# A change to a kernel

A Trainium2 kernel in Tile for eight cores. Each change is traced through the code before it is run; then its result is given, and at the end why.

## The inputs

From the reference program:

~~~python
kernel_name = 'mk_adaln_d1_jaxref_r8_9634cd'
~~~

The reference program's inputs, by name, type and shape, before any split over the cores:

~~~text
L0_attn_hidden_states: bfloat16 [4, 256, 256]
L0_attn_Wq: bfloat16 [256, 2048]
L0_attn_Wk: bfloat16 [256, 2048]
L0_attn_Wv: bfloat16 [256, 2048]
L0_attn_Wo: bfloat16 [2048, 256]
L0_ffn_w_gate: bfloat16 [1024, 256]
L0_ffn_w_up: bfloat16 [1024, 256]
L0_ffn_w_down: bfloat16 [256, 1024]
L0_c: bfloat16 [4, 256]
L0_wmod: bfloat16 [256, 1536]
~~~

## The kernel

This version passes the check below.

~~~python
import concourse.bass as bass
from concourse import mybir
from concourse.libnrt import (
    TRN2_NUM_CORES_PER_NODE,
    PhysicalAddress,
    get_dma_mask_from_physical,
    logical_to_physical_core_id,
)
BF = mybir.dt.bfloat16
F32 = mybir.dt.float32
U32 = mybir.dt.uint32
ALU = mybir.AluOpType
ACTF = mybir.ActivationFunctionType
AX = mybir.AxisListType
NEG = -1.0e30
ROOT_SCALE = 128.0 ** -0.25
EPS = 1e-5
ARMS = 4 * TRN2_NUM_CORES_PER_NODE
def input_shard_spec():
    pair = ("core_a", "core_b")
    return {
        "L0_attn_hidden_states": (pair, None, None),
        "L0_c": (pair, None),
        "L0_attn_Wq": (None, "hbm"),
        "L0_attn_Wk": (None, "hbm"),
        "L0_attn_Wv": (None, "hbm"),
        "L0_attn_Wo": ("hbm", None),
        "L0_ffn_w_gate": (pair + ("hbm",), None),
        "L0_ffn_w_up": (pair + ("hbm",), None),
        "L0_ffn_w_down": (None, pair + ("hbm",)),
    }
WARM, KEEP = 6, 4
ORDER = """Bp2 Bp3 Be2D Bp1 Be3D Bp0 Be1D Sp01 Be0A Bp5 X001 Bp6 X101 E001 Sp00 E101 Be6D Bp4 Be5A Mp X100 Be4A R01 Sp10
X000 Vp3 E100 Mr Ms N001D X110 Xo E000 Bp7 Mg Ve3A Sp02 R00 N101D N000G Gp Be7D E110 Vp2 Ge N100G X002 Sp03 X102
Ve2A Fp H3 X103 Tp00 E002 Fe Vp0 H1 E102 Te00 Vp1 E103 H5 X003 Sp12 R02 Ve0A X010 Sp11 N102G X012 Tp01 E003 X011
Fs H2 Ve1A R03 Te01 E010 N002G N103D Op00 N003D Op01 E011 X111 H7 Tp03 Oe00D Oe01A Tp02 Te03 E111 H0 Wp00 Te02
Wp01 E012 R11 H4 Op03 X112 Sp13 R10 Oe03A Op02 N110D N011G E112 N010D Wp03 X013 Tp10 Oe02A N111G R12 X113 E013
Wp02 Te10 N012G E113 Tp11 Pa Op10 N112G Te11 Oe10A R13 N013D Ps Op11 H6 N113D Tp12 Oe11A Tp13 Te12 Wp10 Te13
Wp11 Op12 Op13 Oe12A Oe13A Wp12 Rw rp Wp13 Rp D"""
def kernel(tc, ins, outs):
    nc = tc.nc
    x, c = ins["L0_attn_hidden_states"], ins["L0_c"]
    wq, wk, wv, wo = (ins["L0_attn_W" + k] for k in "qkvo")
    wg, wu, wd, wmod = ins["L0_ffn_w_gate"], ins["L0_ffn_w_up"], ins["L0_ffn_w_down"], ins["L0_wmod"]
    out = outs[0]
    PE, ACT, DVE, POOL = (mybir.EngineType.PE, mybir.EngineType.Activation, mybir.EngineType.DVE,
                          mybir.EngineType.Pool)
    with (
        tc.sbuf_pool(name="sb", bufs=1) as sb,
        tc.sbuf_pool(name="wk", bufs=8) as wkp,
        tc.psum_pool(name="ps3", bufs=3) as ps3,
        tc.psum_pool(name="ps", bufs=2) as ps,
        tc.psum_pool(name="ps1", bufs=1) as ps1,
    ):
        def psum(tag, shape, dt=F32):
            pool = {"acc": ps1, "proj": ps3}.get(tag, ps)
            return pool.tile(shape, dt, tag=tag, name=tag)
        xt = sb.tile([128, 2, 256], BF, name="xt")
        nc.sync.dma_start(out=xt[:], in_=x[:, :, :].rearrange("b (t p) d -> p (b t) d", p=128))
        cT = sb.tile([128, 2, 1], BF, name="cT")
        with nc.allow_non_contiguous_dma(reason="tiny"):
            nc.scalar.dma_start(out=cT[:], in_=c[:, :].rearrange("b (k p) -> p k b", p=128))
        nc.scalar.preload_act_table_set("natural_log_exp_and_others")
        wm = sb.tile([128, 2, 1536], BF, name="wm")
        wmv = wmod[:, :].rearrange("(k p) f -> p k f", p=128)
        wqs = sb.tile([128, 2, 1024], BF, name="wqs")
        wks = sb.tile([128, 2, 1024], BF, name="wks")
        wvs = sb.tile([128, 2, 1024], BF, name="wvs")
        wos = sb.tile([128, 8, 256], BF, name="wos")
        wgn = sb.tile([128, 256], BF, name="wgn")
        wun = sb.tile([128, 256], BF, name="wun")
        wdn = sb.tile([128, 2, 128], BF, name="wdn")
        def load_w(dst, src, hh):
            s = slice(512 * hh, 512 * hh + 512)
            nc.sync.dma_start(out=dst[:, :, s], in_=src[:, s].rearrange("(k p) f -> p k f", p=128))
        nc.sync.dma_start(out=wm[:, :, 0:512], in_=wmv[:, :, 0:512])
        load_w(wks, wk, 0)
        load_w(wqs, wq, 0)
        load_w(wvs, wv, 0)
        load_w(wks, wk, 1)
        load_w(wqs, wq, 1)
        nc.sync.dma_start(out=wm[:, :, 512:1536], in_=wmv[:, :, 512:1536])
        load_w(wvs, wv, 1)
        nc.sync.dma_start(out=wos[:], in_=wo[:, :].rearrange("(h p) f -> p h f", p=128))
        nc.sync.dma_start(out=wgn[:], in_=wg[:, :])
        nc.sync.dma_start(out=wun[:], in_=wu[:, :])
        nc.sync.dma_start(out=wdn[:], in_=wd[:, :].rearrange("(k p) f -> p k f", p=128))
        zer = sb.tile([128, 512], BF, name="zer")
        epst = sb.tile([128, 1], F32, name="epst")
        ident = sb.tile([128, 128], BF, name="ident")
        every = sb.tile([128, 8, 256], BF, name="every")
        part = sb.tile([128, 256], BF, name="part")
        recv = sb.tile([128, 8, 256], BF, name="recv")
        fin = sb.tile([128, 256], BF, name="fin")
        wmine = sb.tile([128, 768], BF, name="wmine")
        wall = sb.tile([128, 8, 768], BF, name="wall")
        st = sb.tile([128, 2, 6], F32, name="st")
        mv = sb.tile([128, 2, 2], F32, name="mv")
        rs = sb.tile([128, 2], F32, name="rs")
        xh = sb.tile([128, 2, 256], BF, name="xh")
        with tc.manual_schedule(engines={POOL}):
            nc.gpsimd.memset(ident[:].bitcast(U32), 0)
            nc.gpsimd.affine_select(out=ident[:], in_=ident[:], pattern=[[-1, 128]], compare_op=ALU.not_equal,
                                    fill=1.0, base=0, channel_multiplier=1)
            pid_p = nc.gpsimd.partition_id()
            half_p = nc.gpsimd.snap(pid_p % 2)
            nc.gpsimd.memset(every[:].rearrange("p r d -> p (r d)").bitcast(U32), 0)
        def ln_rstd(out, var, nm):
            lv = sb.tile([128, var.shape[1]], F32, name=nm)
            nc.scalar.activation(lv[:], var, ACTF.Ln, bias=epst[:])
            nc.scalar.activation(out, lv[:], ACTF.Exp, scale=-0.5)
        es = sb.tile([128, 2], F32, name="es")
        sl = sb.tile([128, 2], F32, name="sl")
        shl = sb.tile([128, 2, 2], BF, name="shl")
        def mod_matmuls(j0, n):
            mp = psum("pt", [128, n, 2])
            for j in range(n):
                for k in range(2):
                    nc.tensor.matmul(mp[:, j, :], wm[:, k, 128 * (j0 + j):128 * (j0 + j) + 128], shl[:, k, :],
                                     start=(k == 0), stop=(k == 1))
            return mp
        def modulate(dst, tps, m):
            nc.vector.tensor_scalar(dst[:, 0, :], tps[0][:], m[:, 2:3], m[:, 0:1], ALU.mult, ALU.add)
            nc.scalar.activation(dst[:, 1, :], tps[1][:], ACTF.Identity, bias=m[:, 1:2], scale=m[:, 3:4])
        with tc.collective(replica_groups=[list(range(8))], shared_outs=[wall[:], recv[:], every[:]], sems=3) as cc:
            hT = sb.tile([128, 2, 256], BF, name="hT")
            m1 = sb.tile([128, 4], F32, name="m1")
            warm = psum("s", [128, 512])
            with tc.manual_schedule(engines={PE, DVE}):
                nc.vector.memset(zer[:].bitcast(U32), 0)
                nc.vector.memset(epst[:], EPS)
                pid = nc.vector.partition_id()
                half = nc.vector.snap(pid % 2)
                half_t = nc.tensor.snap(nc.tensor.partition_id() % 2)
                own_t = nc.tensor.snap(half_t * 128)
                oth_t = nc.tensor.snap(128 - half_t * 128)
                peer = nc.vector.snap(nc.s_assert_within(
                    pid + 1 - half * 2, 0, 7,
                    skip_runtime_bounds_check_because="p^1 of a core index below 8 is below 8") * 256)
                for _ in range(WARM):
                    nc.tensor.matmul(warm[:], zer[:, 0:128], zer[:], start=True, stop=True)
                for t in range(2):
                    nc.vector.bn_stats(st[:, t, :], xt[:, t, :])
                nc.scalar.activation(es[:], cT[:, :, 0], ACTF.Exp, scale=-1.0)
                nc.vector.tensor_scalar(es[:], es[:], 1.0, None, ALU.add)
                nc.vector.bn_aggr(mv[:, 0, :], st[:, 0, :])
                nc.vector.reciprocal(es[:], es[:])
                nc.vector.bn_aggr(mv[:, 1, :], st[:, 1, :])
                ln_rstd(rs[:], mv[:, :, 1], "lv1")
                nc.vector.tensor_mul(sl[:], es[:], cT[:, :, 0])
                nc.vector.tensor_scalar(xh[:, 0, :], xt[:, 0, :], mv[:, 0, 0:1], None, ALU.subtract)
                nc.vector.tensor_copy(shl[:, :, 0], sl[:])
                nc.vector.tensor_scalar(xh[:, 1, :], xt[:, 1, :], mv[:, 1, 0:1], None, ALU.subtract)
                nc.vector.tensor_sub(shl[:, :, 1], sl[:], shl[:, :, 0])
                mp = mod_matmuls(0, 4)
                dg = sb.tile([128, 2, 128], BF, name="dg")
                for t in range(2):
                    nc.vector.tensor_scalar(dg[:, t, :], ident[:], rs[:, t:t + 1], None, ALU.mult)
                tps = []
                for k in range(2):
                    tp = psum("proj", [128, 256])
                    for t, at in ((0, oth_t), (1, own_t)):
                        nc.tensor.matmul(tp[:, bass.ds(at, 128)], xh[:, t, 128 * k:128 * k + 128], dg[:, t, :],
                                         start=True, stop=True)
                    tps.append(tp)
                nc.vector.tensor_reduce(m1[:], mp[:], AX.X, ALU.add)
                nc.vector.tensor_scalar(m1[:, 2:4], m1[:, 2:4], 1.0, None, ALU.add)
                modulate(hT, tps, m1)
            mask = sb.tile([128, 2, 256], BF, name="mask")
            maskq = sb.tile([128, 2, 256], BF, name="maskq")
            nc.gpsimd.memset(mask[:].rearrange("p a b -> p (a b)").bitcast(U32), 0)
            for t in range(2):
                m = mask[:, t, :]
                nc.gpsimd.affine_select(out=m, in_=m, pattern=[[-1, 256]], compare_op=ALU.is_ge, fill=NEG,
                                        base=31 + 128 * t, channel_multiplier=1)
                nc.gpsimd.affine_select(out=m, in_=m, pattern=[[1, 256]], compare_op=ALU.is_ge, fill=NEG,
                                        base=31 - 128 * t, channel_multiplier=-1)
                nc.gpsimd.memset(mask[:, t, 0:16], 0.0)
            nc.gpsimd.memset(mask[0:16, 0, :], 0.0)
            mflat = mask[:].rearrange("p a b -> p (a b)")
            for i in range(2):
                for j in range(2):
                    a0 = 256 * (1 - i) + 128 * (1 - j)
                    a1 = 256 * i + 128 * j
                    nc.gpsimd.tensor_copy(maskq[:, i, 128 * j:128 * j + 128],
                                          mflat[:, bass.ds(half_p * (a1 - a0) + a0, 128)])
            x_own = sb.tile([128, 256], BF, name="x_own")
            nc.gpsimd.tensor_copy(x_own[:], xt[:].rearrange("p t d -> p (t d)")[:, bass.ds(half_p * 256, 256)])
            qk = sb.tile([128, 8, 512], BF, name="qk")
            v = sb.tile([128, 2, 1024], BF, name="v")
            wog = sb.tile([128, 8, 256], BF, name="wog")
            wdg = sb.tile([128, 8, 256], BF, name="wdg")
            st_s, st_P, st_pT, st_oT = {}, {}, {}, {}
            acc = {}
            tiles = {}
            def evac(engine, dst, src, scale=None):
                if engine == "A":
                    if scale is None:
                        nc.scalar.copy(dst, src)
                    else:
                        nc.scalar.activation(dst, src, ACTF.Copy, scale=scale)
                elif scale is None:
                    nc.vector.tensor_copy(dst, src)
                else:
                    nc.vector.tensor_scalar(dst, src, scale, None, ALU.mult)
            def Bp(h):
                p = tiles["B", h] = psum("proj", [128, 512])
                cols = slice(128 * h, 128 * h + 128)
                for w, dst in ((wks, p[:, 256:512]), (wqs, p[:, 0:256])):
                    for k in range(2):
                        nc.tensor.matmul(dst, w[:, k, cols], hT[:, k, :], start=(k == 0), stop=(k == 1))
            def Be(h, engine):
                evac(engine, qk[:, h, :], tiles["B", h][:], ROOT_SCALE)
            def Vp(i):
                hh, t = divmod(i, 2)
                p = tiles["V", i] = psum("proj", [128, 512])
                for k in range(2):
                    nc.tensor.matmul(p[:], hT[:, k, 128 * t:128 * t + 128], wvs[:, k, 512 * hh:512 * hh + 512],
                                     start=(k == 0), stop=(k == 1))
            def Ve(i, engine):
                hh, t = divmod(i, 2)
                evac(engine, v[:, t, 512 * hh:512 * hh + 512], tiles["V", i][:])
            def Sp(ph, q):
                s = tiles["S", ph, q] = psum("s", [128, 2, 256])
                for j in range(2):
                    h = 2 * q + j
                    nc.tensor.matmul(s[:, j, :], qk[:, h, 128 * ph:128 * ph + 128], qk[:, h, 256:512],
                                     start=True, stop=True)
                for nm, shape, dt in (("nm", [128, 2], F32), ("sm", [128, 2], F32), ("ri", [128, 2], F32),
                                      ("P", [128, 2, 256], BF), ("Pn", [128, 2, 256], BF)):
                    tiles[nm, ph, q] = wkp.tile(shape, dt, name=nm)
            def X(j, ph, q):
                s = tiles["S", ph, q]
                nc.vector.tensor_tensor_reduce(s[:, j, :], s[:, j, :], maskq[:, ph, :], -1.0, 3.0e38,
                                               ALU.add, ALU.min, tiles["nm", ph, q][:, j:j + 1])
            def E(j, ph, q):
                nc.scalar.activation(tiles["P", ph, q][:, j, :], tiles["S", ph, q][:, j, :], ACTF.Exp,
                                     bias=tiles["nm", ph, q][:, j:j + 1], scale=-1.0,
                                     accum_out=tiles["sm", ph, q][:, j:j + 1])
            def R(ph, q):
                nc.vector.reciprocal(tiles["ri", ph, q][:], tiles["sm", ph, q][:])
            def N(j, ph, q, engine):
                P, Pn, ri = (tiles[nm, ph, q] for nm in ("P", "Pn", "ri"))
                if engine == "G":
                    nc.gpsimd.tensor_tensor(Pn[:, j, :], P[:, j, :], ri[:, j:j + 1].to_broadcast([128, 256]), ALU.mult)
                else:
                    nc.vector.tensor_scalar(Pn[:, j, :], P[:, j, :], ri[:, j:j + 1], None, ALU.mult)
            def Tp(ph, q):
                tp = tiles["T", ph, q] = psum("pt", [128, 2, 2, 128], BF)
                for j in range(2):
                    for k in range(2):
                        nc.tensor.transpose(tp[:, j, k, :], tiles["Pn", ph, q][:, j, 128 * k:128 * k + 128], ident[:])
            def Te(ph, q):
                pT = tiles["pT", ph, q] = wkp.tile([128, 2, 2, 128], BF, name="pT")
                nc.vector.tensor_copy(pT[:].bitcast(U32), tiles["T", ph, q][:].bitcast(U32))
            def Op(ph, q):
                o = tiles["O", ph, q] = psum("proj", [128, 2, 128])
                for j in range(2):
                    h = 2 * q + j
                    for k in range(2):
                        nc.tensor.matmul(o[:, j, :], v[:, k, 128 * h:128 * h + 128], tiles["pT", ph, q][:, j, k, :],
                                         start=(k == 0), stop=(k == 1))
            def Oe(ph, q, engine):
                oT = tiles["oT", ph, q] = wkp.tile([128, 2, 128], BF, name="oT")
                evac(engine, oT[:], tiles["O", ph, q][:])
            def Xo():
                acc[1] = psum("proj", [128, 1, 256])
                nc.tensor.matmul(acc[1][:, 0, :], ident[:], x_own[:], start=True, stop=False, skip_group_check=True)
            def Wp(ph, q, first=False, last=False):
                if ph == 0 and first:
                    acc[0] = psum("acc", [128, 1, 256])
                w = wog if ph else wos
                for j in range(2):
                    nc.tensor.matmul(acc[ph][:, 0, :], tiles["oT", ph, q][:, j, :], w[:, 2 * q + j, :],
                                     start=(ph == 0 and first and j == 0), stop=(last and j == 1),
                                     skip_group_check=True)
            def Pa():
                nc.vector.tensor_tensor(part[:], acc[0][:, 0, :], grow[:, 0:256], ALU.mult)
            def Ps():
                sent["part"] = cc.remote_dma_broadcast_einops(recv[:], part[:], remote_sem=cc.sems[1],
                                                              repeat="R p f -> S p R f")
            sent = {}
            msc = sb.tile([128, 4], F32, name="msc")
            grow = sb.tile([128, 512], BF, name="grow")
            gc = sb.tile([128, 2, 2, 1], BF, name="gc")
            m2 = sb.tile([128, 8], F32, name="m2")
            def Mp():
                tiles["M"] = mod_matmuls(4, 8)
            def Mr():
                nc.vector.tensor_reduce(m2[:], tiles["M"][:], AX.X, ALU.add)
            def Mg():
                g_in = m2[:].rearrange("p (a b) -> p a b", b=2)[:, 0:4:3, :]
                gt = sb.tile([128, 2, 2], F32, name="gt")
                gs = sb.tile([128, 2, 2], F32, name="gs")
                nc.vector.tensor_scalar(gt[:], g_in, 0.25, -0.25, ALU.max, ALU.add)
                nc.vector.tensor_scalar(gs[:], g_in, 0.0, 0.5, ALU.is_ge, ALU.mult)
                nc.vector.tensor_add(gt[:], gt[:], gs[:])
                nc.vector.scalar_tensor_tensor(gc[:, :, :, 0], g_in, -0.25, gt[:], ALU.min, ALU.add)
            def Ms():
                nc.gpsimd.tensor_copy(msc[:, 0:2], m2[:, 2:4])
                nc.gpsimd.tensor_scalar(msc[:, 2:4], m2[:, 4:6], 1.0, None, ALU.add)
            def Gp():
                gp = tiles["G"] = psum("pt", [128, 512])
                for i in range(4):
                    nc.tensor.matmul(gp[:, 128 * i:128 * i + 128], gc[:, i // 2, i % 2, :].to_broadcast([128, 128]),
                                     ident[:], start=True, stop=True)
            def Ge():
                nc.scalar.copy(grow[:], tiles["G"][:])
            def H(h):
                nc.gpsimd.tensor_tensor(wog[:, h, :], wos[:, h, :], grow[:, 0:256], ALU.mult)
            def Rw():
                cc.wait_inc(cc.sems[1], sent["part"], acquire=[recv[:]])
            def rp():
                tiles["rp"] = sb.tile([128, 256], BF, name="rp")
                nc.vector.tensor_copy(tiles["rp"][:], recv[:].rearrange("p r d -> p (r d)")[:, bass.ds(peer, 256)])
            def Rp(last=False):
                nc.tensor.matmul(acc[1][:, 0, :], ident[:], tiles["rp"][:], start=False, stop=last,
                                 skip_group_check=True)
            def Fp():
                tp = tiles["F"] = psum("pt", [128, 768], BF)
                for i, (src, k) in enumerate(((wgn, 0), (wgn, 1), (wun, 0), (wun, 1))):
                    nc.tensor.transpose(tp[:, 128 * i:128 * i + 128], src[:, 128 * k:128 * k + 128], ident[:])
                for k in range(2):
                    nc.tensor.transpose(tp[:, 512 + 128 * k:640 + 128 * k], wdn[:, k, :], ident[:])
            def Fe():
                nc.vector.tensor_copy(wmine[:].bitcast(U32), tiles["F"][:].bitcast(U32))
            def Fs():
                sent["w"] = cc.remote_dma_broadcast_einops(wall[:], wmine[:], remote_sem=cc.sems[0],
                                                           repeat="R p f -> S p R f")
            def D():
                cc.wait_inc(cc.sems[0], sent["w"], acquire=[wall[:]])
                for r in range(4):
                    nc.gpsimd.tensor_tensor(wdg[:, 2 * r:2 * r + 2, :], wall[:, 2 * r:2 * r + 2, 512:768],
                                            grow[:, None, 256:512].to_broadcast([128, 2, 256]), ALU.mult)
            stages = dict(Bp=Bp, Be=Be, Vp=Vp, Ve=Ve, Sp=Sp, X=X, E=E, R=R, N=N, Tp=Tp, Te=Te, Op=Op, Oe=Oe, Xo=Xo, Wp=Wp,
                          Pa=Pa, Ps=Ps, Mp=Mp, Mr=Mr, Mg=Mg, Ms=Ms, Gp=Gp, Ge=Ge, H=H, Rw=Rw, rp=rp, Rp=Rp, Fp=Fp, Fe=Fe,
                          Fs=Fs, D=D)
            order = ORDER.split()
            sums = ([i for i in order if i.startswith("Wp0")], [i for i in order if i.startswith("Wp1") or i == "Rp"])
            with tc.manual_schedule(engines={PE, POOL, DVE, ACT}):
                for item in order:
                    name = item.rstrip("ADG0123456789") or item
                    rest = item[len(name):]
                    args = [int(ch) if ch.isdigit() else ch for ch in rest]
                    kw = {}
                    if name == "Wp":
                        seq = sums[args[0]]
                        kw = dict(first=item == seq[0], last=item == seq[-1])
                    elif name == "Rp":
                        kw = dict(last=item == sums[1][-1])
                    stages[name](*args, **kw)
                x2 = acc[1]
                warm2 = psum("s", [128, 512])
                for _ in range(KEEP):
                    nc.tensor.matmul(warm2[:], zer[:, 0:128], zer[:], start=True, stop=True)
                st2 = sb.tile([128, 6], F32, name="st2")
                mv2 = sb.tile([128, 2], F32, name="mv2")
                rs2 = sb.tile([128, 1], F32, name="rs2")
                nc.vector.bn_stats(st2[:], x2[:, 0, :])
                nc.vector.bn_aggr(mv2[:], st2[:])
                ln_rstd(rs2[:], mv2[:, 1:2], "lv2")
                silu_first = sb.tile([128, 1], F32, name="silu_first")
                nc.scalar.activation(silu_first[:], rs2[:], ACTF.Silu)
                h2 = sb.tile([128, 256], BF, name="h2")
                nc.vector.tensor_scalar(h2[:], x2[:, 0, :], mv2[:, 0:1], None, ALU.subtract)
                dg2 = sb.tile([128, 128], BF, name="dg2")
                nc.vector.tensor_scalar(dg2[:], ident[:], rs2[:], None, ALU.mult)
                h2T = sb.tile([128, 2, 128], BF, name="h2T")
                tps = []
                for k in range(2):
                    tp = psum("pt", [128, 128])
                    nc.tensor.matmul(tp[:], h2[:, 128 * k:128 * k + 128], dg2[:], start=True, stop=True)
                    tps.append(tp)
                nc.tensor.matmul(warm2[:], zer[:, 0:128], zer[:], start=True, stop=True)
                for k in range(2):
                    nc.vector.tensor_scalar(h2T[:, k, :], tps[k][:], msc[:, 2 + k:3 + k], msc[:, k:k + 1],
                                            ALU.mult, ALU.add)
                gd = sb.tile([128, 8, 128], BF, name="gd")
                sgs = []
                def ffn_in(tag, q, off):
                    p = psum(tag, [128, 2, 128])
                    for i in range(2):
                        for k in range(2):
                            nc.tensor.matmul(p[:, i, :], wall[:, 2 * q + i, off + 128 * k:off + 128 * k + 128],
                                             h2T[:, k, :], start=(k == 0), stop=(k == 1))
                    return p
                def ffn_gate(q):
                    p = ffn_in("s", q, 0)
                    sg = wkp.tile([128, 2, 128], BF, name="sg")
                    nc.scalar.activation(sg[:], p[:], ACTF.Silu)
                    sgs.append(sg)
                def ffn_up(q):
                    p = ffn_in("proj" if q < 3 else "pt", q, 256)
                    nc.vector.tensor_tensor(gd[:, 2 * q:2 * q + 2, :], sgs[q][:], p[:], ALU.mult)
                for item in "g0 g1 u0 g2 u1 g3 u2 u3".split():
                    (ffn_gate if item[0] == "g" else ffn_up)(int(item[1]))
                for hb in range(8):
                    nc.tensor.matmul(x2[:, 0, :], gd[:, hb, :], wdg[:, hb, :], start=False, stop=(hb == 7),
                                     skip_group_check=True)
            nc.vector.tensor_copy(fin[:], x2[:, 0, :])
            for arm in tc.SwitchCoreId([POOL], n=ARMS):
                rank = arm.logical % 8
                src = int(arm) % TRN2_NUM_CORES_PER_NODE
                dst = logical_to_physical_core_id(arm.logical - rank, arm.node_id_4, trn_type="TRN2")
                pa = PhysicalAddress.from_phys(dst)
                engines = get_dma_mask_from_physical(src, dst)
                cc.remote_dma(every[:, rank, :], fin[:], remote_sem=cc.sems[2], pid=pa.pnc, routing_id=pa.rid,
                              dma_engine_mask=engines)
                if rank == 0:
                    total = sum(
                        bin(get_dma_mask_from_physical(
                            logical_to_physical_core_id(arm.logical + r, arm.node_id_4, trn_type="TRN2"), dst)).count("1")
                        for r in range(8))
                    cc.wait_inc(cc.sems[2], total, acquire=[every[:]])
        nc.sync.dma_start(out=out[:, :, :].flatten_outer_dims().rearrange("(r p) f -> p r f", r=8, p=128), in_=every[:])
~~~

## The check

Each version is built for the chip and then run in the instruction-level simulator with its race detector on. The run must end, and the outputs must be finite and agree with the reference within bounds. A version can fail by a data race, a semaphore race, a deadlock, NaN or inf, wrong values, a read of memory that it has not written, or a refusal by the build. The simulator fills memory that was never written with NaN and refuses most reads of bytes that still belong to an earlier tile. Tile gives a tile its slot at its first write; tiles of one tag take their slots in the order in which the code first writes them, while other ready work may be reordered; a deadlock over slots is found when the kernel is built.

## Change 1, to the kernel above

~~~diff
--- before.py
+++ after.py
@@ -30,13 +30,13 @@
         "L0_ffn_w_down": (None, pair + ("hbm",)),
     }
 WARM, KEEP = 6, 4
-ORDER = """Bp2 Bp3 Be2D Bp1 Be3D Bp0 Be1D Sp01 Be0A Bp5 X001 Bp6 X101 E001 Sp00 E101 Be6D Bp4 Be5A Mp X100 Be4A R01 Sp10
-X000 Vp3 E100 Mr Ms N001D X110 Xo E000 Bp7 Mg Ve3A Sp02 R00 N101D N000G Gp Be7D E110 Vp2 Ge N100G X002 Sp03 X102
-Ve2A Fp H3 X103 Tp00 E002 Fe Vp0 H1 E102 Te00 Vp1 E103 H5 X003 Sp12 R02 Ve0A X010 Sp11 N102G X012 Tp01 E003 X011
-Fs H2 Ve1A R03 Te01 E010 N002G N103D Op00 N003D Op01 E011 X111 H7 Tp03 Oe00D Oe01A Tp02 Te03 E111 H0 Wp00 Te02
-Wp01 E012 R11 H4 Op03 X112 Sp13 R10 Oe03A Op02 N110D N011G E112 N010D Wp03 X013 Tp10 Oe02A N111G R12 X113 E013
-Wp02 Te10 N012G E113 Tp11 Pa Op10 N112G Te11 Oe10A R13 N013D Ps Op11 H6 N113D Tp12 Oe11A Tp13 Te12 Wp10 Te13
-Wp11 Op12 Op13 Oe12A Oe13A Wp12 Rw rp Wp13 Rp D"""
+ORDER = """Bp3 Bp1 Be3A Vp0 Be1A Bp0 Ve0D Bp7 Be0D Bp6 Be7A Sp00 Be6D Bp4 Bp5 X000 Be4A X100 Sp03 E000 Be5D Vp2 E100 Bp2
+X003 Ve2A X103 Sp12 R00 Be2D Vp3 E003 N000G E103 Sp02 X012 N100G Vp1 X112 Ve3A X102 Fp E112 X002 Sp01 Tp00 R03
+E102 Fe N003G Sp11 E002 Xo Te00 Mp Fs N103G X001 E012 R02 Mr Ms X101 N002G E001 Tp03 Mg Sp13 E101 N102G Te03 Gp
+X013 Ve1A Op03 R01 Tp02 X113 Ge N001G Op00 X111 Sp10 E113 Te02 N101G X010 Oe00A H4 E013 Oe03D Tp01 X110 Wp00
+E010 H0 Op02 R13 Te01 Wp03 E110 R12 N013G X011 Op01 Oe02A N112D R10 N113G Oe01A N012D Wp02 N010D E011 Tp12 N110D
+H6 Wp01 E111 Te12 Tp13 H7 Pa Op12 R11 Te13 Tp10 Ps Oe12A H3 N011D Op13 N111D Te10 H2 Tp11 Oe13A Op10 Te11 H5
+Wp13 Oe10A Op11 H1 Wp12 Oe11A Wp11 Rw rp Wp10 Rp D"""
 def kernel(tc, ins, outs):
     nc = tc.nc
     x, c = ins["L0_attn_hidden_states"], ins["L0_c"]
@@ -227,14 +227,15 @@
                     nc.tensor.matmul(s[:, j, :], qk[:, h, 128 * ph:128 * ph + 128], qk[:, h, 256:512],
                                      start=True, stop=True)
                 for nm, shape, dt in (("nm", [128, 2], F32), ("sm", [128, 2], F32), ("ri", [128, 2], F32),
+                                      ("neg", [128, 2, 256], F32),
                                       ("P", [128, 2, 256], BF), ("Pn", [128, 2, 256], BF)):
                     tiles[nm, ph, q] = wkp.tile(shape, dt, name=nm)
             def X(j, ph, q):
-                s = tiles["S", ph, q]
-                nc.vector.tensor_tensor_reduce(s[:, j, :], s[:, j, :], maskq[:, ph, :], -1.0, 3.0e38,
-                                               ALU.add, ALU.min, tiles["nm", ph, q][:, j:j + 1])
+                nc.vector.tensor_tensor_reduce(tiles["neg", ph, q][:, j, :], tiles["S", ph, q][:, j, :],
+                                               maskq[:, ph, :], -1.0, 3.0e38, ALU.add, ALU.min,
+                                               tiles["nm", ph, q][:, j:j + 1])
             def E(j, ph, q):
-                nc.scalar.activation(tiles["P", ph, q][:, j, :], tiles["S", ph, q][:, j, :], ACTF.Exp,
+                nc.scalar.activation(tiles["P", ph, q][:, j, :], tiles["neg", ph, q][:, j, :], ACTF.Exp,
                                      bias=tiles["nm", ph, q][:, j:j + 1], scale=-1.0,
                                      accum_out=tiles["sm", ph, q][:, j:j + 1])
             def R(ph, q):
~~~

### Trace

1. The diff by hunk.
 - `ORDER` is replaced. It drives the issue order on PE, POOL, DVE and ACT inside `tc.manual_schedule`, so it touches tags "proj" (3 banks), "s" (2), "pt" (2), "acc" (1), the evacuation engines (A, D, G suffixes), and the places of `Fs`, `Ps`, `Rw`, `D`.
 - `Sp` gains a `wkp` tile "neg", [128, 2, 256] F32, 2048 bytes per partition, 8 slots.
 - `X` writes its elementwise result to `tiles["neg", ph, q][:, j, :]` instead of back into the PSUM tile `s`.
 - `E` reads "neg" instead of `tiles["S", ph, q]`.

2. Is the new list complete? `Bp` gives 3,1,0,7,6,4,5,2, and `Be` gives 3A,1A,0D,7A,6D,4A,5D,2D. `Vp` and `Ve` both give 0,2,3,1. `Sp` gives 00,03,12,02,01,11,13,10. `H` gives 4,0,6,7,3,2,5,1. `Oe` gives 00,03,02,01,12,13,10,11. Nothing is missing, and each parses through `item.rstrip("ADG0123456789") or item`, the bare `D` included.

3. Does any item read before its writer in the list? First trip: `Sp00` reads `qk` heads 0 and 1; `Be1A` and `Be0D` precede it. `Sp03` needs heads 6 and 7, after `Be7A` and `Be6D`. `Sp12` and `Sp02` need heads 4 and 5, after `Be4A` and `Be5D`. `Sp01` needs 2 and 3, after `Be3A` and `Be2D`. The remaining `Sp` items use heads already evacuated.

4. Softmax chains. `R00` follows `E000` and `E100`. `R03` follows `E003`, `E103`; `R02` follows `E102`, `E002`; `R01` follows `E001`, `E101`. `R13` follows `E113`, `E013`; `R12` follows `E112`, `E012`; `R10` follows `E010`, `E110`; `R11` follows `E011`, `E111`. The tightest transpose is the last: `N011D ... N111D Te10 H2 Tp11`, with both N items ahead of it. `Tp12` follows `N112D` and `N012D`; `Tp10` follows `N010D` and `N110D`. All hold.

5. Values and output projection. `Op03` is the first user of `v`; heads 6 and 7 lie in columns 768 to 1023, written by `Ve2A` and `Ve3A`, both earlier. `Op00` needs `Ve0D` and `Ve1A`; `Ve1A` comes just before `Op03`. Each `Te` precedes its `Op` and each `Oe` its `Wp`. `wog` reads: `Wp13` after `H6`, `H7`; `Wp12` after `H4`, `H5`; `Wp11` after `H3`, `H2`; `Wp10` after `H0`, `H1`. `Ge` precedes `H4` and `Pa`.

6. Accumulation flags. The phase-0 sequence is `Wp00 Wp03 Wp02 Wp01`; `first=item == seq[0]` gives the start to `Wp00`, which also creates `acc[0]`. `Pa` follows `Wp01`. The phase-1 list is `Wp13 Wp12 Wp11 Wp10 Rp`, and `Xo` opened the bank with `start=True`. `acc[1]` has its own bank, so no other group's first matmul clears its bits; the Trainium skill (PSUM) says such a clear covers the whole 2 KiB bank of the output and only that bank. The stop lands on `Rp`, while the FFN later adds with `start=False`. On the chip the stop flag has no effect, so the sum is preserved.

7. Could "proj" block? Tiles in order, up to the FFN: two `tps`, B3, B1, V0, B0, B7, B6, B4, B5, V2, B2, V3, V1, `acc[1]`, O03, O00, O02, O01, O12, O13, O10, O11. B1 needs a `tps` tile freed by `modulate`. B0 needs B3 evacuated (`Be3A`, before). Middle: `Vp2` finds B6, B4 and B5 evacuated by `Be6D`, `Be4A`, `Be5D`. At `Xo`, V2, B2 and V3 are gone and only V1 is live. From there two banks remain. `Op03` takes one and `Op00` takes V1's after `Ve1A`. `Op02` comes after `Oe00A` and `Oe03D`, `Op12` after `Oe02A` and `Oe01A`, `Op13` with only O12 possibly live, and `Op11` after `Oe10A`. There is always a bank whose releases lie earlier in the list.

8. Could "s" block? `Sp12` follows `X000`, `X100`; `Sp02` follows `X003`, `X103`; `Sp01` follows `X012`, `X112`; `Sp11` follows `X102`, `X002`; `Sp13` follows `X001`, `X101`. The delicate one is `Sp10`: `X013`, `X113` and `X111` are before it, but `X011` is after it. Under strict rotation `Sp10` would want S11's bank and wait for `X011`, which sits behind `X010` on DVE, and that would be a cycle. Is allocation a strict rotation? Tile allocates from a free pool, and the code depends on that: `acc[1]` holds a "proj" bank to the end while later "proj" tiles pass through the other two. S13's bank is free after `X113`, so `Sp10` takes it.

   This order also relies on the new `E`: S banks now release at `X`, with no ACT read to wait for. `E013` and `E113` come later or nearby without holding PSUM.

9. Could "pt" block? Order, up to the FFN: modulation, F, T00, M, T03, G, T02, T01, T12, T13, T10, T11. `Mp` follows `Fe` and `Te00`; `Tp03` follows `Mr`; `Gp` follows `Te03`; `Tp02` has only G live. `Tp01` follows `Te02`, and `Ge` as well. `Tp12` follows `Te01`, `Tp10` follows `Te13`, `Tp11` follows `Te10`. Two banks suffice. Since each engine's order is a projection of one list that can execute in sequence, no wait cycle forms locally.

10. The new operand. `tensor_tensor_reduce` has one PSUM input (`S`), one SBUF input (`maskq`) and an F32 SBUF output; the skill's limit of one PSUM tensor input for VectorE is kept. All operands start at partition 0, so the rule on two SBUF inputs in different quadrants is not touched.

    Values: "neg" = -(S + mask), and "nm" is its minimum. `E` computes exp(-neg + nm) = exp(S + mask - max), as before, still in F32.

11. Are the bytes written before they are read, and kept? `X(j)` writes all 256 columns of half j, and `E(j)` follows it in the list; Tile adds the DVE to ACT wait. The eight (ph, q) pairs use eight "neg" slots, so none is reused. Growth is 16 KiB per partition. The large tiles come to about 80 KiB for `sb` and 48 KiB for `wkp`, far under 208 KiB.

12. Communication. `Fs` follows `Fe`; `Ps` follows `Pa`; `Rw rp` precede `Rp`; `D` is last. `Fs` and `Ps` precede both waits on every core, and they still use `cc.sems[0]` and `cc.sems[1]`, so no core waits ahead of its own send. `part` and `wmine` are written once only.

13. Weight arrival. `Bp7` now precedes the first `Sp`, while `load_w(wks, wk, 1)` and `load_w(wqs, wq, 1)` come late on the sync queue. PE waits longer, but those loads depend on nothing from PE, so the cost is time.

14. Weighing: no fault was found. The riskiest new access is `Sp10` taking a bank while S11 is unread; `X113` before it closes that by freeing S13's bank. The "neg" hand-over is fully written and tracked. The forecast is that the version passes.

Verdict before the run: it passes the check (chance of passing: 91 in 100).

### Result

The version passed the check.

## Why change 1 passed

A near version deadlocked:

~~~text
concourse.bass_interp.DeadlockException: Deadlock detected!
Tile s_396 (needed by I-397, InstMatmult from kernel.py::227) is waiting for a slot of tag 's' (without tag= or offset=, a tile's tag is its name) of pool 'ps' (bufs=2); all of that tag's slots are held by s_341, s_367.
If the tiles on a line above must be live at the same time, raise bufs= for their tag or give some of them another tag.
Core 0, ins I-398, InstMatmult from kernel.py::227 deadlocked waiting for instruction I-397, InstMatmult from kernel.py::227 to start in instruction I-398
[cut]
~~~

From that version to this one:

~~~diff
--- before.py
+++ after.py
@@ -31,11 +31,11 @@
     }
 WARM, KEEP = 6, 4
-ORDER = """Bp1 Bp3 Be1A Vp0 Be3A Bp0 Ve0D Bp7 Be0D Bp6 Be7A Sp00 Be6A Xo Bp2 X100 X000 Sp03 E100 Mp X003 Be2A Vp2 Mr Ms
-X103 E003 Sp13 Mg Vp3 E103 Ve2D Gp E000 Sp10 R03 X113 Bp4 Ge N003D X010 Fp Ve3A H5 Be4D Sp01 E010 Bp5 Fe H2 E113
-Vp1 X001 H0 Be5A X101 N103D Ve1A H6 Sp02 R00 X013 Tp03 E101 X002 H7 N100D E001 X102 H1 E002 Te03 Sp12 R01 N000D
-H4 E102 Op03 X012 Tp00 Oe03A X112 N101G E012 Te00 Wp03 N001G Sp11 R02 E112 X110 Op00 N002D Fs E110 H3 N102D Tp01
-R12 X011 Tp02 Oe00A N012G Te01 E013 Wp00 R10 Te02 Op01 N112G E011 R13 N010D Op02 Oe01D N013G Tp12 Oe02A N110D
-Wp01 X111 N113G Wp02 Te12 E111 Tp10 Pa Op12 Te10 Tp13 Ps Oe12A R11 Op10 N011D N111D Wp12 Te13 Oe10A Tp11 Wp10
-Te11 Op13 Op11 Oe13D Oe11A Wp13 Wp11 Rw rp Rp D"""
+ORDER = """Bp3 Bp1 Be3A Vp0 Be1A Bp0 Ve0D Bp7 Be0D Bp6 Be7A Sp00 Be6D Bp4 Bp5 X000 Be4A X100 Sp03 E000 Be5D Vp2 E100 Bp2
+X003 Ve2A X103 Sp12 R00 Be2D Vp3 E003 N000G E103 Sp02 X012 N100G Vp1 X112 Ve3A X102 Fp E112 X002 Sp01 Tp00 R03
+E102 Fe N003G Sp11 E002 Xo Te00 Mp Fs N103G X001 E012 R02 Mr Ms X101 N002G E001 Tp03 Mg Sp13 E101 N102G Te03 Gp
+X013 Ve1A Op03 R01 Tp02 X113 Ge N001G Op00 X111 Sp10 E113 Te02 N101G X010 Oe00A H4 E013 Oe03D Tp01 X110 Wp00
+E010 H0 Op02 R13 Te01 Wp03 E110 R12 N013G X011 Op01 Oe02A N112D R10 N113G Oe01A N012D Wp02 N010D E011 Tp12 N110D
+H6 Wp01 E111 Te12 Tp13 H7 Pa Op12 R11 Te13 Tp10 Ps Oe12A H3 N011D Op13 N111D Te10 H2 Tp11 Oe13A Op10 Te11 H5
+Wp13 Oe10A Op11 H1 Wp12 Oe11A Wp11 Rw rp Wp10 Rp D"""
 def kernel(tc, ins, outs):
     nc = tc.nc
~~~

The tight place is tag "s" of pool `ps` with two banks. A bank is freed only when both X items of its tile have read it. Tile takes any free slot of a tag. If none is free, PE waits, and DVE, in list order under `tc.manual_schedule`, cannot pass an X that needs the waiting Sp.

In this version the sequence runs `Sp13 ... X013 ... X113 ... X111 Sp10 ... X010 ... X011`. At `Sp10` the S11 tile still needs `X011`, which stands behind `X010`. But `X013` and `X113` have freed the S13 bank, so `Sp10` starts. `Sp00` finds a bank that no earlier Sp has used, and every Sp between the two finds one bank whose two X items precede it.

The near version's list has `Sp13 Mg Vp3 E103 Ve2D Gp E000 Sp10 R03 X113 Bp4 Ge N003D X010 ... Sp01`. At `Sp01` each of the two open tiles has had one X: S13 still lacks `X013` and S10 lacks `X110`. Both stand after `X001`, which needs `Sp01`.

The message says a tile of tag 's' with "(bufs=2)" waits while its slots "are held by s_341, s_367". Counting one number for each tile and each instruction along that list, S13 at 341 puts S10 at 367, the tile of `Sp01` at 396 and its first matmul at I-397, so the holders are S13 and S10. The rule comes from the message and from the order in the code.

On a chip. No chip run of this version is shown, and a pass in the simulator leaves that open.

The trace in hindsight. The forecast was right. Step 8 decided it, by tracing which bank is free at `Sp10`.

Step 8 is false in "This order also relies on the new `E`". With E reading S, the bank of S13 would be freed by `E013`; on ACT that follows `E113` and `Oe00A` and precedes `E010`, and `E113`, `Oe00A` and `E013` do not need `Sp10`. The other Sp items also wait only for E items that ACT reaches without them, so no cycle arises (not run).

Step 14 is false in calling S11 "unread" at `Sp10`: `X111` stands ahead of it and has read one half, as step 8 says.

The result settles step 8's doubt about strict rotation, which would have given `Sp10` the bank of S11, and the space estimate of step 11: nine tags at 8 slots make about 48 KiB.

To carry over. When an issue list is reordered around a tag with two PSUM slots, check at each new tile of that tag that one earlier tile has all its reads ahead in the list; two half-read tiles whose last reads stand behind a read of the new tile on the same engine deadlock.
